# A change to a kernel

A Trainium2 kernel in raw Bass. Each change is traced through the code before it is run; then its result is given, and at the end why.

## The kernel

This version passes the check below. Parts that the changes do not touch are left out, as marked.

~~~python
import math
from contextlib import ExitStack
import numpy as np
import concourse.bass as bass
from concourse import mybir
F32 = mybir.dt.float32
F16 = mybir.dt.float16
U32 = mybir.dt.uint32
ALU = mybir.AluOpType
ACT = mybir.ActivationFunctionType
AX_X = mybir.AxisListType.X
P = 128
BATCH, SEQ, D = 16, 256, 128
HALVES = SEQ // P
TILES = BATCH * HALVES
# ... lines 16 to 18 left out
HEADS, SETS = 16, 4
HD = D // HEADS
EPS = 1e-5
FREQ = 2 * SEQ
BANK = 512
CONV_BATCHES = 4
CONV_CHUNKS = BATCH // CONV_BATCHES
FFN_TILES = 4
# ... lines 27 to 34 stand in the diff
RDEN_MIN, RDEN_MAX = 1e-15, 1e25
MASKED = -1e38
def dft_constants():
    n = np.arange(SEQ)
    f = np.arange(SEQ)
    ang = 2.0 * np.pi * np.outer(f, n) / FREQ
    cos, sin = np.cos(ang), -np.sin(ang)
    nyq = np.cos(np.pi * n)
    sin_packed = sin.copy()
    sin_packed[0] = nyq
    forward = np.concatenate([cos, sin_packed])
# ... lines 46 to 50 left out
    inverse = np.concatenate([weight * cos, np.concatenate([nyq[None] / FREQ, (weight * sin)[1:]])])
# ... lines 52 to 55 left out
def shape_constants():
    forward, taps, inverse = dft_constants()
    k = np.arange(P)[:, None]
    q = np.arange(P)[None, :]
    keep = np.where(k <= q, 1.0, 0.0).astype(np.float32)
    return {
        "c_forward": forward,
        "c_taps": taps,
        "c_inverse": inverse,
        "c_ramp": np.tile(np.arange(SEQ, dtype=np.float32), (P, 1)),
        "c_eye": np.eye(P, dtype=np.float32),
# ... lines 67 to 72 stand in the diff
    def __init__(self, ctx, nc, name):
        self.sem, self.value = ctx.enter_context(nc.semaphore(name)), 0
    def add(self, n):
        self.value += n
        return (self, self.value)
class Stream:
    def __init__(self, name):
        self.name, self.items, self.seen = name, [], {}
    def wait(self, *events):
        for ev in events:
            if ev is None:
                continue
            signal, value = ev
            if self.seen.get(signal, 0) < value:
                self.seen[signal] = value
                self.items.append((signal.sem, value))
    def do(self, build, signal=None):
        self.items.append((build, signal.sem if signal else None, 1))
        return signal.add(1) if signal else None
    def dma(self, build, signal):
        self.items.append((build, signal.sem, 16))
        return signal.add(16)
# ... lines 95 to 99 left out
    def play(self, eng):
        for item in self.items:
            if len(item) == 2:
                eng.wait_ge(*item)
# ... lines 104 to 107 left out
class Banks:
    def __init__(self, psum, numbers):
        self.views = [psum[:, n * BANK:(n + 1) * BANK] for n in numbers]
        self.free, self.at = [[] for _ in numbers], 0
    def take(self):
        i = self.at
        self.at = (i + 1) % len(self.views)
        before, self.free[i] = self.free[i], []
        return self.views[i], before, self.free[i]
def general_attention(ctx, nc, dr, psum, start, stream, normed, attended, wqkv, wproj, eye):
    own = ExitStack()
    def sb(name, shape, dt=F32):
        return own.enter_context(nc.sbuf_tensor(name, shape, dt))
# ... lines 121 to 126 left out
    masked = sb("gen_masked", [P, HALVES, SEQ])
# ... lines 128 to 137 left out
    do = nc.dram_tensor("gen_o", [BH, SETS, SEQ, HD], F32, kind="Internal").ap()
# ... lines 139 to 146 left out
    wrote = None
    for b in range(BATCH):
        heads = slice(b * HEADS, (b + 1) * HEADS)
        pe.wait(wrote)
# ... lines 151 to 154 left out
        done = act.do(lambda e: e.copy(xt[:], psum[:, 0:SEQ]), a_g)
# ... lines 156 to 171 left out
        sync.dma(lambda e, heads=heads: e.dma_start(dk[heads], qk[:, SETS, :]), s_g)
        for h in range(HALVES):
            wrote = sync.dma(lambda e, h=h, heads=heads: e.dma_start(
                dv[heads, h * P:(h + 1) * P, :].rearrange("n t d -> t n d"),
                vt[:, h, :].rearrange("t (n d) -> t n d", d=HD)), s_g)
    pe.wait(wrote)
    act.wait(wrote)
    dve.wait(wrote, mask_here)
    sync.wait(wrote)
# ... lines 181 to 196 left out
    def loop_pe(e):
        with e.Fori(0, BH) as i:
            e.wait_ge(l_in.sem, i * IN + IN)
            for g in range(SETS):
                for h in range(HALVES):
                    last = e.matmul(psum[:, g * BANK + h * SEQ:g * BANK + (h + 1) * SEQ], q_h[:, g, h * P:(h + 1) * P],
                                    k_h[:], start=True, stop=True)
            last.then_inc(l_p.sem, 1)
            e.wait_ge(l_v.sem, i * VN + 4)
            for g in range(SETS):
                for k in range(HALVES):
                    for h in range(HALVES):
                        at = (SETS + g) * BANK + (k * HALVES + h) * P
                        last = e.transpose(psum[:, at:at + P], weights[:, g * HALVES + h, k * P:(k + 1) * P], eye[:])
            last.then_inc(l_p.sem, 1)
            e.wait_ge(l_a.sem, i * AN + 2)
            for g in range(SETS):
                for h in range(HALVES):
                    for k in range(HALVES):
                        at = (k * HALVES + h) * P
                        last = e.matmul(psum[:, (g * HALVES + h) * HD:(g * HALVES + h + 1) * HD],
                                        turned_w[:, g, at:at + P], v_h[:, k, :], start=(k == 0), stop=(k == HALVES - 1))
            last.then_inc(l_p.sem, 1)
    def loop_dve(e):
        with e.Fori(0, BH) as i:
            e.wait_ge(l_p.sem, i * PEN + 1)
            for g in range(SETS):
                last = e.tensor_tensor(raw[:, g], psum[:, g * BANK:g * BANK + HALVES * SEQ].rearrange(
                    "p (h k) -> p h k", k=SEQ), masked[:], ALU.add)
            last.then_inc(l_v.sem, 1)
# ... lines 227 to 229 left out
            e.tensor_scalar(shift[:], peak[:], -SCALE, None, ALU.mult).then_inc(l_v.sem, 1)
# ... lines 231 to 233 left out
            e.tensor_tensor(weights[:], weights[:], inv[:].rearrange("p (n a) -> p n a", a=1).to_broadcast(
                [P, SETS * HALVES, SEQ]), ALU.mult).then_inc(l_v.sem, 1)
# ... lines 236 to 239 left out
    def loop_act(e):
        with e.Fori(0, BH) as i:
            e.wait_ge(l_v.sem, i * VN + 3)
            for n in range(SETS * HALVES):
                last = e.activation(weights[:, n, :], raw[:, n // HALVES, n % HALVES, :], ACT.Exp, scale=SCALE,
                                    bias=shift[:, n:n + 1], accum_out=total[:, n:n + 1])
            last.then_inc(l_a.sem, 1)
            e.wait_ge(l_p.sem, i * PEN + 2)
            e.copy(turned_w[:].rearrange("p g n -> p (g n)"), psum[:, SETS * BANK:2 * SETS * BANK]).then_inc(l_a.sem, 1)
# ... lines 249 to 253 left out
    added = None
    for t in range(TILES):
        b, h = divmod(t, HALVES)
        tsync.wait(added)
# ... lines 258 to 265 left out
        done = tact.do(lambda e: e.copy(o_rows[:], psum[:, 0:SETS * P]), a_g)
# ... lines 267 to 271 left out
        added = tdve.do(lambda e, t=t: e.tensor_tensor(attended[:, t, :], psum[:, BANK:BANK + D], stream[:, t, :],
                                                       ALU.add), v_g)
    bodies = []
    for head, loop, tail in ((pe, loop_pe, tpe), (act, loop_act, tact), (dve, loop_dve, tdve),
                             (None, None, None), (sync, loop_sync, tsync)):
        def body(e, head=head, loop=loop, tail=tail):
# ... lines 278 to 281 left out
            e.wait_ge(added[0].sem, added[1])
        bodies.append(body)
    return bodies
def build(nc, dr, out):
    with ExitStack() as ctx:
        def sb(name, shape, dt=F32):
            return ctx.enter_context(nc.sbuf_tensor(name, shape, dt))
# ... lines 289 to 291 left out
        psum = ctx.enter_context(nc.psum_tensor("psum", [P, 8 * BANK], F32))
        stream = sb("stream", [P, TILES, D])
        attended = sb("attended", [P, TILES, D])
        good = sb("good", [P, BATCH + 1])
        bad = sb("bad", [1, 1], mybir.dt.int32)
        normed = sb("normed", [P, TILES, D])
        stats = sb("stats", [P, TILES, 6])
        meanvar = sb("meanvar", [P, TILES, 2])
        rstd = sb("rstd", [P, TILES])
        vareps = sb("vareps", [P, TILES])
        minus_half = sb("minus_half", [P, TILES])
# ... lines 303 to 308 stand in the diff
        w1 = sb("w1", [P, EXPERTS, HIDDEN])
        b1 = sb("b1", [P, EXPERTS * HBLK])
        w2 = sb("w2", [P, EXPERTS * HBLK, D])
        b2 = sb("b2", [EXPERTS, D])
        wqkv = sb("wqkv", [P, (SETS + 2) * D])
        wproj = sb("wproj", [P, SETS, D])
        s_const, s_small, s_dft, s_expw, s_attw = (sig(n) for n in (
# ... lines 316 to 319 left out
        def load(dst, src, signal):
            return sync.dma(lambda e: e.dma_start(dst, src), signal)
# ... lines 322 to 324 left out
        def csb(name, shape, dt=F32):
            return conv_ctx.enter_context(nc.sbuf_tensor(name, shape, dt))
        a_log, c_re = csb("a_log", [P, STATES]), csb("c_re", [P, STATES])
        log_dt, skip_d = csb("log_dt", [P, 1]), csb("skip_d", [P, 1])
        forward = csb("forward", [P, HALVES, 4 * P])
        taps = csb("taps", [P, HALVES, 5 * P])
        inverse = csb("inverse", [P, 4, SEQ])
# ... lines 332 to 336 left out
        tiles_per = CONV_BATCHES * HALVES
        x_here = [load(stream[:, i * tiles_per:(i + 1) * tiles_per, :],
# ... lines 339 to 341 left out
        load(forward[:], dr["c_forward"], s_dft)
        dft_here = load(inverse[:], dr["c_inverse"], s_dft)
        load(wg[:], dr["L0_ffn_Wg"], s_expw)
        load(bg[:], dr["L0_ffn_bg"].rearrange("(a n) -> a n", a=1).to_broadcast([P, EXPERTS]), s_expw)
        load(expert_no[:], dr["c_expert"], s_expw)
        load(b1[:], dr["b1_cols"], s_expw)
        load(b2[:], dr["L0_ffn_b2"], s_expw)
# ... lines 349 to 354 stand in the diff
        def layer_norm(x, t0, n, ready):
            dve.wait(*ready)
            for t in range(t0, t0 + n):
                stats_done = dve.do(lambda e, t=t: e.bn_stats(stats[:, t, :], x[:, t, :]), v_ln)
            dve.wait(stats_done)
            for t in range(t0, t0 + n):
                agg = dve.do(lambda e, t=t: e.bn_aggr(meanvar[:, t, :], stats[:, t, :]), v_ln)
            pool.wait(agg, pow_ready)
            eps_done = pool.do(lambda e: e.tensor_scalar(vareps[:, t0:t0 + n], meanvar[:, t0:t0 + n, 1], EPS, None,
                                                         ALU.add), g_ln)
            pool.wait(eps_done)
            rstd_done = pool.do(lambda e: e.tensor_tensor(rstd[:, t0:t0 + n], vareps[:, t0:t0 + n],
                                                          minus_half[:, t0:t0 + n], ALU.pow), g_ln)
            yield
            dve.wait(rstd_done)
            for t in range(t0, t0 + n):
                done = dve.do(lambda e, t=t: e.tensor_scalar(normed[:, t, :], x[:, t, :], meanvar[:, t, 0:1],
                                                             rstd[:, t:t + 1], ALU.subtract, ALU.mult), v_ln)
            yield done
        def last(gen):
            got = None
            for got in gen:
                pass
# ... lines 378 to 384 stand in the diff
        ktap = csb("ktap", [P, HALVES, D])
        khat = csb("khat", [P, 5, D])
        act.wait(small_here)
        act.do(lambda e: e.activation(neg_a[:], a_log[:], ACT.Exp), a_k)
        exps_done = act.do(lambda e: e.activation(dt[:], log_dt[:], ACT.Exp), a_k)
        dve.wait(exps_done)
        z_done = dve.do(lambda e: e.tensor_scalar(z[:], neg_a[:], dt[:, 0:1], -1.0, ALU.mult, ALU.mult), v_k)
# ... lines 392 to 403 stand in the diff
                mac_done.append(dve.do(lambda e, n=n, c=c: e.tensor_scalar(
                    chain[:, c, :], decay[:, n % ERING, :], c_re[:, n:n + 1], None, ALU.mult), v_k))
            else:
                dve.wait(mac_done[n - CHAINS])
                mac_done.append(dve.do(lambda e, n=n, c=c: e.scalar_tensor_tensor(
                    out=chain[:, c, :], in0=decay[:, n % ERING, :], scalar=c_re[:, n:n + 1],
                    in1=chain[:, c, :], op0=ALU.mult, op1=ALU.add), v_k))
        dve.wait(mac_done[-1])
        summed = dve.do(lambda e: e.tensor_tensor(chain[:, 0:2, :], chain[:, 0:2, :], chain[:, 2:4, :], ALU.add), v_k)
        dve.wait(summed)
# ... lines 414 to 419 stand in the diff
        for h in range(HALVES):
            turned = pe.do(lambda e, h=h, bank=bank: e.transpose(bank[:, h * P:(h + 1) * P],
                                                                 chain[:, 0, h * P:(h + 1) * P], eye[:]), p_k)
        act.wait(turned)
        ktap_done = act.do(lambda e, bank=bank: e.copy(ktap[:], bank[:, 0:HALVES * P]), a_k)
        free.append(ktap_done)
        pe.wait(ktap_done)
        for lo, hi in ((0, 4), (4, 5)):
# ... lines 428 to 431 left out
                    done = pe.do(lambda e, i=i, h=h, lo=lo, bank=bank: e.matmul(
                        bank[:, (i - lo) * P:(i - lo + 1) * P], taps[:, h, i * P:(i + 1) * P], ktap[:, h, :],
                        start=(h == 0), stop=(h == HALVES - 1)), p_k if h == HALVES - 1 else None)
            act.wait(done)
# ... lines 436 to 509 stand in the diff
            xt = msb("xt", [P, 2, CH])
            logits = msb("logits", [P, 2, FFN_TILES, EXPERTS])
            top = msb("top", [P, 2, FFN_TILES, 8])
            top_at = msb("top_at", [P, 2, FFN_TILES, 8], U32)
            top_no = msb("top_no", [P, 2, FFN_TILES, 2])
            gap = msb("gap", [P, 2, FFN_TILES])
            wpair = msb("wpair", [P, 2, 2, FFN_TILES])
            pick = msb("pick", [P, 2, 2, FFN_TILES, EXPERTS])
            comb = msb("comb", [P, 2, FFN_TILES, EXPERTS])
# ... lines 519 to 524 stand in the diff
                    f.extend(fence)
            for s_ in (act, dve, pool):
                s_.wait(*fence)
            xt_free, comb_free, combt_free, hid_free = [None] * 2, [None] * 2, [None] * 2, [None] * 3
            state = {}
            def prologue(ch):
                s, t0 = ch % 2, ch * FFN_TILES
                gen = layer_norm(x, t0, FFN_TILES, [ready_of_tile(t) for t in range(t0, t0 + FFN_TILES)])
                next(gen)
                yield
                normed_done = last(gen)
                yield
                bank, before, free = misc.take()
                pe.wait(normed_done, *before)
# ... lines 539 to 609 left out
                dve.wait(done, normed_done)
# ... lines 611 to 615 left out
            def up(ch, e_):
                s, r = ch % 2, (ch * EXPERTS + e_) % 3
                for k in range(HBLK):
                    bank, before, free = hb.take()
                    pe.wait(state[ch][0], *before)
# ... lines 621 to 629 left out
            def down(ch, e_, relu):
# ... lines 631 to 640 left out
                dve.wait(done, state[ch][1], state.get((ch, "acc")))
                for i in range(FFN_TILES):
                    acc = dve.do(lambda e, i=i, bank=bank: e.scalar_tensor_tensor(
                        out=x[:, t0 + i, :], in0=bank[:, i * P:(i + 1) * P], scalar=comb[:, s, i, e_:e_ + 1],
                        in1=x[:, t0 + i, :], op0=ALU.mult, op1=ALU.add), v_e)
                free.append(acc)
                state[ch, "acc"] = acc
# ... lines 648 to 653 stand in the diff
            for _ in prologue(0):
                pass
            pending = None
            for ch in range(FFN_CHUNKS):
                ahead = prologue(ch + 1) if ch + 1 < FFN_CHUNKS else iter(())
                for e_ in range(EXPERTS):
                    relu = up(ch, e_)
                    if pending:
# ... lines 662 to 681 stand in the diff
        o_tok = asb("o_tok", [P, 2, HALVES, SETS, D])
        rden = asb("rden", [P, BATCH, QUADS * PAIRS, 2 * 2 * LANES])
        in_range = asb("in_range", [P, QUADS * PAIRS * 2 * 2 * LANES])
        o_rows = asb("o_rows", [P, 2, BANK])
        p_a, a_a, v_a, g_a = sig("tensor_attn"), sig("scalar_attn"), sig("vector_attn"), sig("gpsimd_attn")
        s_parts = [sig(f"landed_parts{i}") for i in range(2)]
        s_stack = [sig(f"landed_stack{i}") for i in range(2)]
        misc, ob = Banks(psum, [6, 7]), Banks(psum, [4, 5])
        for bb in (misc, ob):
            for f in bb.free:
                f.extend(fence)
# ... lines 693 to 715 stand in the diff
                done = pe.do(lambda e, h=h, bank=bank: e.transpose(bank[:, h * P:(h + 1) * P],
                                                                   normed[:, HALVES * b + h, :], eye[:]),
                             p_a if h == HALVES - 1 else None)
            act.wait(done, slot_free["x"][s])
            x_done = act.do(lambda e, bank=bank: e.copy(at_x[:, s, :], bank[:, 0:SEQ]), a_a)
            free.append(x_done)
            yield
            for g0 in range(0, SETS + 1, 2):
# ... lines 724 to 730 left out
                act.wait(done, slot_free["parts"][s])
                src = bank[:, 0:n * SEQ].rearrange("p (g t) -> p g t", t=SEQ)
                hi = act.do(lambda e, g0=g0, n=n, src=src: e.copy(parts[:, s, 0, g0:g0 + n, :], src), a_a)
                dve.wait(hi)
                lo = dve.do(lambda e, g0=g0, n=n, src=src: e.tensor_tensor(
                    parts[:, s, 1, g0:g0 + n, :], src, parts[:, s, 0, g0:g0 + n, :], ALU.subtract), v_a)
# ... lines 737 to 755 stand in the diff
            pe.wait(*before)
            for h in range(HALVES):
                done = pe.do(lambda e, h=h, bank=bank: e.matmul(bank[:, h * P:(h + 1) * P],
                                                                at_x[:, s, h * P:(h + 1) * P],
                                                                wqkv[:, (SETS + 1) * D:(SETS + 2) * D],
                                                                start=True, stop=True),
                             p_a if h == HALVES - 1 else None)
            slot_free["x"][s] = done
            act.wait(done, zeroed, slot_free["v"][s])
            v_done = act.do(lambda e, bank=bank: e.copy(
# ... lines 766 to 791 stand in the diff
                diag, diag, keep[:].rearrange("p (a q) -> p a q", a=1).to_broadcast([P, 2, 2 * P]), ALU.mult), sg), ex
        def weighted(b, grp, half, masked, bank, before):
            c, _ = divmod(grp, PAIRS)
            s, pb = b % 2, (b * QUADS * PAIRS + grp) % 3
            if half == 0:
                pe.wait(*before, ready[b][1])
            for m, ex in masked:
                pe.wait(m)
            for lane in range(LANES):
                o = bank[SLOT * lane:SLOT * (lane + 1)]
                if half == 0:
                    done = pe.do(lambda e, lane=lane, o=o: e.matmul(
                        o, vstack[:, s, 0, c * LANES + lane, :], prob[:, pb, lane, 0:2 * SEQ],
                        start=True, stop=False))
                else:
                    done = pe.do(lambda e, lane=lane, o=o: e.matmul(
                        o[:, SEQ:2 * SEQ], vstack[:, s, 1, c * LANES + lane, :], prob[:, pb, lane, 2 * SEQ:UNIT],
                        start=False, stop=True), p_a if lane == LANES - 1 else None)
            if half == 1:
                probs_free[pb] = done
                if grp == QUADS * PAIRS - 1:
# ... lines 813 to 824 stand in the diff
                done = pe.do(lambda e, n=n: e.transpose(tb[:, n * P:(n + 1) * P], o_sb[:, r, n * P:(n + 1) * P], eye[:]),
                             p_a if n == 3 else None)
            o_free[r] = done
            heads = tb.rearrange("p (n r) -> p n r", r=SLOT)
            rd = rden[:, b, grp, :].rearrange("p (n a) -> p n a", a=1)
            dve.wait(done)
            rec = dve.do(lambda e: e.reciprocal(rd, heads[:, :, HD:HD + 1]), v_a)
            dve.wait(rec, slot_free["otok"][s] if grp == 0 else None)
            nrm = dve.do(lambda e: e.tensor_tensor(
                o_tok[:, s, :, 2 * pair:2 * pair + 2, c * SLOT:(c + 1) * SLOT].rearrange("p h k (j d) -> p h k j d", d=HD),
                heads[:, :, 0:HD].rearrange("p (h k j) d -> p h k j d", h=HALVES, k=2),
                rd.rearrange("p (h k j) a -> p h k j a", h=HALVES, k=2).to_broadcast([P, HALVES, 2, LANES, HD]),
                ALU.mult), v_a)
            tfree.append(nrm)
            return nrm
# ... lines 840 to 842 left out
        def attn_epilogue(b, nrm):
            s = b % 2
            rd = rden[:, b].rearrange("p g n -> p (g n)")
            dve.wait(nrm)
            low = dve.do(lambda e: e.tensor_scalar(in_range[:], rd, RDEN_MIN, None, ALU.is_ge), v_a)
            dve.wait(low)
            counted[0] = dve.do(lambda e: e.scalar_tensor_tensor(
                out=in_range[:], in0=rd, scalar=RDEN_MAX, in1=in_range[:], op0=ALU.is_le, op1=ALU.mult,
                accum_out=good[:, b:b + 1]), v_a)
            for h in range(HALVES):
                bank, before, free = misc.take()
                pe.wait(nrm, *before)
                for g in range(SETS):
                    done = pe.do(lambda e, g=g, h=h, bank=bank: e.transpose(
                        bank[:, g * P:(g + 1) * P], o_tok[:, s, h, g, :], eye[:]), p_a if g == SETS - 1 else None)
                act.wait(done, rows_free[h])
                copied = act.do(lambda e, h=h, bank=bank: e.copy(o_rows[:, h, :], bank), a_a)
                free.append(copied)
                if h == HALVES - 1:
                    slot_free["otok"][s] = done
                yield
                bank, before, free = misc.take()
                pe.wait(copied, *before)
                for g in range(SETS):
                    done = pe.do(lambda e, g=g, h=h, bank=bank: e.matmul(
                        bank[:, 0:D], o_rows[:, h, g * P:(g + 1) * P], wproj[:, g, :], start=(g == 0),
                        stop=(g == SETS - 1)), p_a if g == SETS - 1 else None)
                rows_free[h] = done
                t = HALVES * b + h
                dve.wait(done)
                added = dve.do(lambda e, t=t, bank=bank: e.tensor_tensor(attended[:, t, :], bank[:, 0:D],
                                                                         stream[:, t, :], ALU.add), v_a)
                free.append(added)
                attn_done[t] = added
                yield
        for _ in attn_prologue(0):
# ... lines 879 to 917 stand in the diff
        bank, before, free = misc.take()
        pe.wait(counted[0], *before)
        turned = pe.do(lambda e: e.transpose(bank[0:1, 0:P], good[:, BATCH:BATCH + 1], eye[:]), p_a)
        dve.wait(turned)
        counted[0] = dve.do(lambda e: e.reduce_sum(good[0:1, 0:1], bank[0:1, 0:P], AX_X), v_a)
        dve.wait(counted[0])
        bad_known = dve.do(lambda e: e.tensor_scalar(bad[:], good[0:1, 0:1], float(BATCH * SEQ * HEADS * SETS) - 0.5,
                                                     None, ALU.is_lt), v_a)
        att.close()
        main_over = [bad_known, attn_done[TILES - 1], (p_a, p_a.value), (a_a, a_a.value), (g_a, g_a.value)]
        for q_ in (pe, act, dve, pool, sync):
            q_.wait(*main_over)
        general = general_attention(ctx, nc, dr, psum, main_over, stream, normed, attended, wqkv, wproj, eye)
        for q_, g_ in zip((pe, act, dve, pool, sync), general):
            q_.branch(bad, g_)
        def store(ch, acc):
# ... lines 934 to 940 stand in the diff
        block.gpsimd(lambda e: pool.play(e))
        block.scalar(lambda e: act.play(e))
        block.vector(lambda e: dve.play(e))
        block.tensor(lambda e: pe.play(e))
OUT_SHAPE = (BATCH, SEQ, D)
def kernel(**inputs):
# ... lines 947 to 956 left out
    dr = {k: nc.dram_tensor(k, a.shape, mybir.dt.from_np(a.dtype), kind="ExternalInput").ap()
# ... lines 958 to 962 left out
~~~

## The check

Each version is built for the chip and then run in the instruction-level simulator with its race detector on. The run must end, and the outputs must be finite and agree with the reference within bounds. A version can fail by a data race, a semaphore race, a deadlock, NaN or inf, wrong values, a read of memory that it has not written, or a refusal by the build. The simulator fills memory that was never written with NaN and refuses most reads of bytes that still belong to an earlier tile.

## Change 1, to the kernel above

~~~diff
--- before.py
+++ after.py
@@ -27,8 +27,6 @@
 FFN_CHUNKS = TILES // FFN_TILES
 QUADS, LANES = 4, 4
 SLOT = 32
-PARTS = 4
-NSTACK = SETS * QUADS
 SCALE = 1.0 / math.sqrt(HD)
 PAIRS = SETS // 2
 UNIT = 3 * 2 * P
@@ -67,6 +65,7 @@
         "c_keep": np.concatenate([keep, keep], axis=1),
         "c_masked": np.stack([np.where(np.arange(SEQ)[None, :] <= k + P * h, 0.0, MASKED) for h in range(HALVES)],
                              axis=1).astype(np.float32),
+        "c_lanes": (np.arange(P)[:, None] // HD % LANES == np.arange(LANES)[None, :]).astype(np.float32),
         "c_expert": np.tile(np.arange(EXPERTS, dtype=np.float32), (P, FFN_TILES, 1)),
     }
 class Signal:
@@ -303,6 +302,7 @@
         eye = sb("eye", [P, P])
         ramp = sb("ramp", [P, SEQ])
         keep = sb("keep", [P, 2 * P])
+        lanes = sb("lanes", [P, LANES])
         expert_no = sb("expert_no", [P, FFN_TILES, EXPERTS])
         wg = sb("wg", [P, EXPERTS])
         bg = sb("bg", [P, EXPERTS])
@@ -349,6 +349,7 @@
         load(w1[:], dr["L0_ffn_W1"].rearrange("e d h -> d e h"), s_expw)
         expw_here = load(w2[:], dr["L0_ffn_W2"].rearrange("e (k p) d -> p (e k) d", p=P), s_expw)
         load(keep[:], dr["c_keep"], s_attw)
+        load(lanes[:], dr["c_lanes"], s_attw)
         load(wqkv[:], dr["w_attn_cols"], s_attw)
         attw_here = load(wproj[:], dr["w_proj_rows"], s_attw)
         pow_ready = pool.do(lambda e: e.memset(minus_half[:], -0.5), g_ln)
@@ -378,7 +379,7 @@
             return got
         a_k, v_k, p_k = sig("scalar_taps"), sig("vector_taps"), sig("tensor_taps")
         v_y, g_y, p_f, p_y = sig("vector_conv"), sig("gpsimd_conv"), sig("tensor_forward"), sig("tensor_inverse")
-        CHAINS, ERING = 4, 8
+        CHAINS, ERING, LN_AT = 4, 8, (32,)
         neg_a, dt, z = csb("neg_a", [P, STATES]), csb("dt", [P, 1]), csb("z", [P, STATES])
         decay = csb("decay", [P, ERING, SEQ])
         chain = csb("chain", [P, CHAINS, SEQ])
@@ -392,12 +393,15 @@
         act.wait(z_done)
         dve.wait(small_here)
         mac_done = []
-        ln0 = layer_norm(stream, 0, tiles_per, [x_here[0]])
+        ln_ready = [last(layer_norm(stream, 0, tiles_per, [x_here[0]]))]
         for n in range(STATES):
             if n >= ERING:
                 act.wait(mac_done[n - ERING])
             decayed = act.do(lambda e, n=n: e.activation(decay[:, n % ERING, :], ramp[:], ACT.Exp,
                                                          scale=z[:, n:n + 1]), a_k)
+            if n in LN_AT:
+                ch = len(ln_ready)
+                ln_ready.append(last(layer_norm(stream, ch * tiles_per, tiles_per, [x_here[ch]])))
             dve.wait(decayed)
             c = n % CHAINS
             if n < CHAINS:
@@ -414,6 +418,70 @@
         summed = dve.do(lambda e: e.tensor_tensor(chain[:, 0, :], chain[:, 0, :], chain[:, 1, :], ALU.add), v_k)
         dve.wait(summed)
         taps_done = dve.do(lambda e: e.tensor_tensor(chain[:, 0, 0:1], chain[:, 0, 0:1], skip_d[:], ALU.add), v_k)
+        prod = csb("prod", [P, 2, 4, BANK])
+        yhat = csb("yhat", [P, 2, 4, BANK])
+        conv_done = []
+        fb, ib = Banks(psum, [0, 1, 2, 3]), Banks(psum, [4, 5])
+        yhat_read, prod_read = [None, None], [None, None]
+        fwd, y_done, inv_done = {}, {}, {}
+        def forward_chunk(ch):
+            un = normed[:, ch * tiles_per:(ch + 1) * tiles_per, :].rearrange("p (b h) m -> p h b m", h=HALVES)
+            pe.wait(ln_ready[ch])
+            for i in (0, 2, 1, 3):
+                bank, before, free = fb.take()
+                pe.wait(*before)
+                for h in range(HALVES):
+                    done = pe.do(lambda e, i=i, h=h, bank=bank, un=un: e.matmul(
+                        bank, forward[:, h, i * P:(i + 1) * P], un[:, h], start=(h == 0), stop=(h == HALVES - 1)),
+                        p_f if h == HALVES - 1 else None)
+                fwd[ch, i] = (bank, free, done)
+        def products(ch):
+            s = ch % 2
+            y_done[ch] = []
+            for f in range(2):
+                (re, re_free, re_done), (im, im_free, im_done) = fwd[ch, f], fwd[ch, 2 + f]
+                dve.wait(re_done, im_done, prod_read[f])
+                last_cos = 4 if f == 0 else 1
+                for n, (src, free, k) in enumerate(((re, re_free, f), (im, im_free, 2 + f),
+                                                    (re, re_free, 2 + f), (im, im_free, last_cos))):
+                    done = dve.do(lambda e, n=n, src=src, k=k, f=f: e.tensor_tensor(
+                        prod[:, f, n, :].rearrange("p (b m) -> p b m", m=D), src.rearrange("p (b m) -> p b m", m=D),
+                        khat[:, k:k + 1, :].to_broadcast([P, CONV_BATCHES, D]), ALU.mult), v_y)
+                    if n >= 2:
+                        free.append(done)
+                    if n == 1:
+                        both = done
+                pool.wait(both, yhat_read[s])
+                eng_re = pool.do(lambda e, s=s, f=f: e.tensor_tensor(yhat[:, s, f, :], prod[:, f, 0, :], prod[:, f, 1, :],
+                                                                     ALU.subtract), g_y)
+                pool.wait(done)
+                eng_im = pool.do(lambda e, s=s, f=f: e.tensor_tensor(yhat[:, s, 2 + f, :], prod[:, f, 2, :],
+                                                                     prod[:, f, 3, :], ALU.add), g_y)
+                prod_read[f] = eng_im
+                y_done[ch] += [eng_re, eng_im]
+        def inverse_chunk(ch):
+            s = ch % 2
+            pe.wait(*y_done[ch])
+            for h in range(HALVES):
+                bank, before, free = ib.take()
+                pe.wait(*before)
+                for i in range(4):
+                    done = pe.do(lambda e, i=i, h=h, s=s, bank=bank: e.matmul(
+                        bank, inverse[:, i, h * P:(h + 1) * P], yhat[:, s, i, :], start=(i == 0), stop=(i == 3)),
+                        p_y if i == 3 else None)
+                yhat_read[s] = done
+                inv_done[ch, h] = (bank, free, done)
+        def residual(ch):
+            for h in range(HALVES):
+                bank, free, done = inv_done[ch, h]
+                dve.wait(done)
+                half = stream[:, ch * tiles_per:(ch + 1) * tiles_per, :].rearrange("p (b h) m -> p h b m", h=HALVES)[:, h]
+                added = dve.do(lambda e, bank=bank, half=half: e.tensor_tensor(
+                    half, bank.rearrange("p (b m) -> p b m", m=D), half, ALU.add), v_y)
+                free.append(added)
+            conv_done.append(added)
+        pe.wait(dft_here)
+        forward_chunk(0)
         kb = Banks(psum, [6, 7])
         pe.wait(taps_done, dft_here)
         bank, before, free = kb.take()
@@ -436,74 +504,24 @@
             khat_done = act.do(lambda e, lo=lo, hi=hi, bank=bank: e.copy(khat[:, lo:hi, :], bank[:, 0:(hi - lo) * P]),
                                a_k)
             free.append(khat_done)
-        prod = csb("prod", [P, 2, 4, BANK])
-        yhat = csb("yhat", [P, 2, 4, BANK])
-        conv_done = []
-        fb, ib = Banks(psum, [0, 1, 2, 3]), Banks(psum, [4, 5])
-        yhat_read = [None, None]
-        ln_ready = [last(ln0)]
-        for ch in range(1, CONV_CHUNKS):
-            ln_ready.append(last(layer_norm(stream, ch * tiles_per, tiles_per, [x_here[ch]])))
-        fwd = {}
-        def forward_chunk(ch):
-            un = normed[:, ch * tiles_per:(ch + 1) * tiles_per, :].rearrange("p (b h) m -> p h b m", h=HALVES)
-            pe.wait(ln_ready[ch])
-            for i in (0, 2, 1, 3):
-                bank, before, free = fb.take()
-                pe.wait(*before)
-                for h in range(HALVES):
-                    done = pe.do(lambda e, i=i, h=h, bank=bank, un=un: e.matmul(
-                        bank, forward[:, h, i * P:(i + 1) * P], un[:, h], start=(h == 0), stop=(h == HALVES - 1)),
-                        p_f if h == HALVES - 1 else None)
-                fwd[ch, i] = (bank, free, done)
-        pe.wait(dft_here)
-        forward_chunk(0)
+        dve.wait(khat_done)
         for ch in range(CONV_CHUNKS):
-            s = ch % 2
-            dve.wait(khat_done)
-            y_done = []
-            for f in range(2):
-                (re, re_free, re_done), (im, im_free, im_done) = fwd[ch, f], fwd[ch, 2 + f]
-                dve.wait(re_done, im_done)
-                last_cos = 4 if f == 0 else 1
-                for n, (src, free, k) in enumerate(((re, re_free, f), (im, im_free, 2 + f),
-                                                    (re, re_free, 2 + f), (im, im_free, last_cos))):
-                    dve.wait(yhat_read[s])
-                    done = dve.do(lambda e, n=n, src=src, k=k, s=s: e.tensor_tensor(
-                        prod[:, s, n, :].rearrange("p (b m) -> p b m", m=D), src.rearrange("p (b m) -> p b m", m=D),
-                        khat[:, k:k + 1, :].to_broadcast([P, CONV_BATCHES, D]), ALU.mult), v_y)
-                    if n >= 2:
-                        free.append(done)
-                pool.wait(done, yhat_read[s])
-                eng_re = pool.do(lambda e, s=s, f=f: e.tensor_tensor(yhat[:, s, f, :], prod[:, s, 0, :], prod[:, s, 1, :],
-                                                                     ALU.subtract), g_y)
-                eng_im = pool.do(lambda e, s=s, f=f: e.tensor_tensor(yhat[:, s, 2 + f, :], prod[:, s, 2, :],
-                                                                     prod[:, s, 3, :], ALU.add), g_y)
-                if f == 0:
-                    dve.wait(eng_im)
-                y_done += [eng_re, eng_im]
+            products(ch)
+            if len(ln_ready) < CONV_CHUNKS:
+                n = len(ln_ready)
+                ln_ready.append(last(layer_norm(stream, n * tiles_per, tiles_per, [x_here[n]])))
             if ch + 1 < CONV_CHUNKS:
                 forward_chunk(ch + 1)
-            pe.wait(*y_done)
-            for h in range(HALVES):
-                bank, before, free = ib.take()
-                pe.wait(*before)
-                for i in range(4):
-                    done = pe.do(lambda e, i=i, h=h, s=s, bank=bank: e.matmul(
-                        bank, inverse[:, i, h * P:(h + 1) * P], yhat[:, s, i, :], start=(i == 0), stop=(i == 3)),
-                        p_y if i == 3 else None)
-                yhat_read[s] = done
-                dve.wait(done)
-                half = stream[:, ch * tiles_per:(ch + 1) * tiles_per, :].rearrange("p (b h) m -> p h b m", h=HALVES)[:, h]
-                added = dve.do(lambda e, bank=bank, half=half: e.tensor_tensor(
-                    half, bank.rearrange("p (b m) -> p b m", m=D), half, ALU.add), v_y)
-                free.append(added)
-            conv_done.append(added)
+            inverse_chunk(ch)
+            if ch:
+                residual(ch - 1)
+        residual(CONV_CHUNKS - 1)
+        conv_inverse_done = inv_done[CONV_CHUNKS - 1, HALVES - 1][2]
         conv_ctx.close()
-        conv_over = [conv_done[-1], done]
+        conv_over = [conv_done[-1], conv_inverse_done]
         CH = FFN_TILES * P
         p_e, a_e, v_e = sig("tensor_experts"), sig("scalar_experts"), sig("vector_experts")
-        def moe(tag, x, ready_of_tile, after_chunk, fence):
+        def moe(tag, x, ready_of_tile, after_chunk, after_norm, fence):
             own = ExitStack()
             def msb(name, shape, dt=F32):
                 return own.enter_context(nc.sbuf_tensor(f"{name}_{tag}", shape, dt))
@@ -519,6 +537,7 @@
             comb_t = msb("comb_t", [EXPERTS, 2, CH])
             hidden = msb("hidden", [P, 3, HBLK, CH])
             own.close()
+            later = []
             misc, hb, yb = Banks(psum, [6, 7]), Banks(psum, [0, 1, 2, 3]), Banks(psum, [4, 5])
             for bb in (misc, hb, yb):
                 for f in bb.free:
@@ -648,6 +667,7 @@
                 if e_ == EXPERTS - 1:
                     comb_free[s] = acc
                     after_chunk(ch, acc)
+                    later[:] = [after_norm(ch, acc)] if after_norm else []
             pe.wait(expw_here)
             dve.wait(expw_here)
             act.wait(expw_here)
@@ -662,20 +682,30 @@
                         down(*pending)
                     pending = (ch, e_, relu)
                     next(ahead, None)
+                    for gen in later:
+                        next(gen, None)
                 for _ in ahead:
                     pass
             down(*pending)
+            for gen in later:
+                last(gen)
             return [acc_ for acc_ in (state[FFN_CHUNKS - 1, "acc"],)]
-        ffn1_done = {}
-        fence = moe("first", stream, lambda t: conv_done[t // tiles_per], lambda ch, acc: ffn1_done.__setitem__(ch, acc), conv_over)
-        scratch = nc.dram_tensor("qk_parts", [2, 2, (SETS + 1) * D, SEQ], F16, kind="Internal").ap()
+        ffn1_normed = {}
+        def norm_for_attention(ch, acc):
+            for ev in layer_norm(stream, ch * FFN_TILES, FFN_TILES, [acc]):
+                ffn1_normed[ch] = ev
+                yield
+        fence = moe("first", stream, lambda t: conv_done[t // tiles_per], lambda ch, acc: None, norm_for_attention, conv_over)
+        ROWS = 2 * LANES * HD
+        scratch = nc.dram_tensor("qk_parts", [2, ROWS, QUADS, SETS + 1, SEQ], F16, kind="Internal").ap()
         att = ExitStack()
         def asb(name, shape, dt=F32):
             return att.enter_context(nc.sbuf_tensor(name, shape, dt))
         at_x = asb("at_x", [P, 2, SEQ])
         parts = asb("parts", [P, 2, 2, SETS + 1, SEQ], F16)
-        qstack = asb("qstack", [P, 2, NSTACK, SEQ], F16)
-        kstack = asb("kstack", [P, 2, HEADS, SEQ], F16)
+        qstack = asb("qstack", [P, 2, QUADS, SETS + 1, SEQ], F16)
+        kfull = asb("kfull", [P, 2, QUADS, SEQ], F16)
+        kstack = asb("kstack", [P, 2, LANES, QUADS, SEQ], F16)
         vstack = asb("vstack", [P, 2, HALVES, HEADS, SLOT])
         prob = asb("prob", [P, 3, LANES, UNIT])
         o_sb = asb("o_sb", [P, 2, BANK])
@@ -693,23 +723,18 @@
         score_banks = [psum[:, 2 * i * BANK:2 * i * BANK + UNIT] for i in range(2)]
         score_free = [list(fence), list(fence)]
         pool.wait(*conv_over, *fence)
-        pool.do(lambda e: e.memset(kstack[:], 0.0), g_a)
         pool.do(lambda e: e.memset(vstack[:], 0.0), g_a)
         zeroed = (g_a, g_a.value)
         pool.wait(zeroed)
         zeroed = pool.do(lambda e: e.memset(vstack[:, :, :, :, HD:HD + 1], 1.0), g_a)
         for q_ in (pe, act, dve):
             q_.wait(*fence, attw_here)
-        slot_free = {"x": [None] * 2, "parts": [None] * 2, "stack": [None] * 2, "v": [None] * 2,
+        slot_free = {"x": [None] * 2, "parts": [None] * 2, "stack": [None] * 2, "kfull": [None] * 2, "v": [None] * 2,
                      "scratch": [None] * 2, "otok": [None] * 2}
         ready = {}
         def attn_prologue(b):
             s = b % 2
-            gen = layer_norm(stream, HALVES * b, HALVES, [ffn1_done[HALVES * b // FFN_TILES]])
-            next(gen)
-            yield
-            normed_done = last(gen)
-            yield
+            normed_done = ffn1_normed[HALVES * b // FFN_TILES]
             bank, before, free = misc.take()
             pe.wait(normed_done, *before)
             for h in range(HALVES):
@@ -737,19 +762,19 @@
                 free.append(lo)
                 yield
             sync.wait(lo, hi, slot_free["scratch"][s])
-            wrote = sync.dma(lambda e: e.dma_start(scratch[s].rearrange("c (g r) t -> r c g t", r=P),
-                                                   parts[:, s]), s_parts[s])
+            for c in range(QUADS):
+                wrote = sync.dma(lambda e, c=c: e.dma_start(
+                    scratch[s].rearrange("(a r) c g t -> r a c (g t)", a=2)[:, :, c],
+                    parts[c * SLOT:(c + 1) * SLOT, s].rearrange("r a g t -> r a (g t)")), s_parts[s])
             slot_free["parts"][s] = wrote
-            sync.wait(wrote, zeroed, slot_free["stack"][s])
-            rows = scratch[s].rearrange("c (n l d) t -> c l d n t", l=LANES, d=HD)
-            for lane in range(LANES):
-                for part in range(PARTS):
-                    at = SLOT * lane + HD * part
-                    qsrc = rows[part // 2, lane, :, 0:NSTACK, :]
-                    ksrc = rows[part % 2, lane, :, NSTACK:NSTACK + QUADS, :]
-                    kdst = kstack[at:at + HD, s].rearrange("d (c l) t -> d c l t", l=LANES)[:, :, lane, :]
-                    sync.dma(lambda e, at=at, qsrc=qsrc: e.dma_start(qstack[at:at + HD, s], qsrc), s_stack[s])
-                    stacked = sync.dma(lambda e, kdst=kdst, ksrc=ksrc: e.dma_start(kdst, ksrc), s_stack[s])
+            sync.wait(wrote, slot_free["stack"][s], slot_free["kfull"][s])
+            twice = scratch[s:s + 1].rearrange("a r c g t -> a r (c g t)").to_broadcast([2, ROWS, QUADS * (SETS + 1) * SEQ])
+            sync.dma(lambda e: e.dma_start(qstack[:, s].rearrange("p c g t -> p (c g t)"), twice), s_stack[s])
+            krows = scratch[s][:, :, SETS, :]
+            half = ROWS // 2
+            sync.dma(lambda e: e.dma_start(kfull[0:ROWS, s], krows), s_stack[s])
+            sync.dma(lambda e: e.dma_start(kfull[ROWS:ROWS + half, s], krows[half:ROWS]), s_stack[s])
+            stacked = sync.dma(lambda e: e.dma_start(kfull[ROWS + half:P, s], krows[0:half]), s_stack[s])
             slot_free["scratch"][s] = stacked
             yield
             bank, before, free = misc.take()
@@ -766,26 +791,35 @@
                 vstack[:, s, :, :, 0:HD].rearrange("p h n d -> p (h n) d"),
                 bank[:, 0:HALVES * D].rearrange("p (n d) -> p n d", d=HD)), a_a)
             free.append(v_done)
-            ready[b] = (stacked, v_done)
+            for _ in range(7):
+                yield
+            dve.wait(stacked, slot_free["stack"][s])
+            for lane in range(LANES):
+                spread = dve.do(lambda e, lane=lane: e.tensor_scalar(
+                    kstack[:, s, lane].rearrange("p c t -> p (c t)"), kfull[:, s].rearrange("p c t -> p (c t)"),
+                    lanes[:, lane:lane + 1], None, ALU.mult), v_a)
+            slot_free["kfull"][s] = spread
+            ready[b] = (spread, v_done, stacked)
         units = [0]
+        POOL_LANES = (0, 2)
         probs_free = [None] * 3
         def scores(b, grp, lane):
             c, pair = divmod(grp, PAIRS)
             s, u, pb = b % 2, units[0] % 2, (b * QUADS * PAIRS + grp) % 3
             units[0] += 1
-            qs = qstack[:, s].rearrange("p (g c) t -> p c g t", c=QUADS)[:, c, 2 * pair:2 * pair + 2, :]
+            qs = qstack[:, s, c, 2 * pair:2 * pair + 2, :]
             sbk = score_banks[u]
-            pe.wait(ready[b][0], *score_free[u])
-            pe.do(lambda e: e.matmul(sbk[:, 0:2 * SEQ], kstack[:, s, c * LANES + lane, 0:P],
+            pe.wait(ready[b][0], ready[b][2], *score_free[u])
+            pe.do(lambda e: e.matmul(sbk[:, 0:2 * SEQ], kstack[:, s, lane, c, 0:P],
                                      qs.rearrange("p g (h q) -> p h g q", q=P), start=True, stop=True))
-            done = pe.do(lambda e: e.matmul(sbk[:, 2 * SEQ:UNIT], kstack[:, s, c * LANES + lane, P:SEQ],
+            done = pe.do(lambda e: e.matmul(sbk[:, 2 * SEQ:UNIT], kstack[:, s, lane, c, P:SEQ],
                                             qs[:, :, P:SEQ], start=True, stop=True), p_a)
             if grp == QUADS * PAIRS - 1 and lane == LANES - 1:
                 slot_free["stack"][s] = done
             act.wait(done, probs_free[pb])
             ex = act.do(lambda e: e.activation(prob[:, pb, lane, :], sbk, ACT.Exp, scale=SCALE), a_a)
             score_free[u] = [ex]
-            eng, sg = (pool, g_a) if lane == LANES - 1 else (dve, v_a)
+            eng, sg = (pool, g_a) if lane in POOL_LANES else (dve, v_a)
             diag = prob[:, pb, lane, :].rearrange("p (n q) -> p n q", q=2 * P)[:, 0:3:2, :]
             eng.wait(ex)
             return eng.do(lambda e: e.tensor_tensor(
@@ -813,12 +847,15 @@
                     slot_free["v"][s] = done
             return done
         o_free = [None] * 2
-        def turn(b, grp, bank, free, done):
+        def turn_copy(b, grp, bank, free, done):
+            r = grp % 2
+            dve.wait(done, o_free[r])
+            copied = dve.do(lambda e: e.tensor_copy(o_sb[:, r, :], bank), v_a)
+            free.append(copied)
+            return copied
+        def turn(b, grp, copied):
             s, r = b % 2, grp % 2
             c, pair = divmod(grp, PAIRS)
-            act.wait(done, o_free[r])
-            copied = act.do(lambda e: e.copy(o_sb[:, r, :], bank), a_a)
-            free.append(copied)
             tb, before, tfree = misc.take()
             pe.wait(copied, *before)
             for n in range(4):
@@ -879,39 +916,43 @@
             pass
         NG = QUADS * PAIRS
         steps = [(b, g) for b in range(BATCH) for g in range(NG)]
-        prev, ahead, behind, prev_turn = None, iter(()), iter(()), None
-        for b, g in steps:
+        ahead, behind = iter(()), iter(())
+        summed, copied_group, masked = None, None, None
+        for n in range(len(steps) + 2):
+            b, g = steps[n] if n < len(steps) else (None, None)
+            back = steps[n - 1] if 1 <= n <= len(steps) else None
             if g == 0:
                 for _ in ahead:
                     pass
                 ahead = attn_prologue(b + 1) if b + 1 < BATCH else iter(())
-            masked = [scores(b, g, 0), scores(b, g, 1)]
-            if prev:
-                (pb_, pg_, pm_) = prev
+            fresh = []
+            if b is not None:
+                fresh.append(scores(b, g, 0))
+            next(ahead, None)
+            if b is not None:
+                fresh.append(scores(b, g, 1))
+            if back:
                 bank, before, free = ob.take()
-                weighted(pb_, pg_, 0, pm_, bank, before)
-            masked += [scores(b, g, 2), scores(b, g, 3)]
-            if prev:
-                done = weighted(pb_, pg_, 1, pm_, bank, before)
-                if prev_turn:
-                    nrm = turn(*prev_turn)
-                    if prev_turn[1] == NG - 1:
-                        for _ in behind:
-                            pass
-                        behind = attn_epilogue(prev_turn[0], nrm)
-                prev_turn = (pb_, pg_, bank, free, done)
+                weighted(*back, 0, masked, bank, before)
+            if b is not None:
+                fresh.append(scores(b, g, 2))
+            if copied_group:
+                tb_, tg_, tc_ = copied_group
+                nrm = turn(tb_, tg_, tc_)
+                if tg_ == NG - 1:
+                    for _ in behind:
+                        pass
+                    behind = attn_epilogue(tb_, nrm)
+                copied_group = None
+            if b is not None:
+                fresh.append(scores(b, g, 3))
             next(ahead, None)
+            if back:
+                done = weighted(*back, 1, masked, bank, before)
+                copied_group = (*back, turn_copy(*back, bank, free, done))
             next(behind, None)
-            next(ahead, None)
-            prev = (b, g, masked)
+            masked = fresh
         for _ in behind:
-            pass
-        nrm = turn(*prev_turn)
-        bank, before, free = ob.take()
-        weighted(prev[0], prev[1], 0, prev[2], bank, before)
-        done = weighted(prev[0], prev[1], 1, prev[2], bank, before)
-        nrm = turn(prev[0], prev[1], bank, free, done)
-        for _ in attn_epilogue(BATCH - 1, nrm):
             pass
         dve.wait(counted[0])
         counted[0] = dve.do(lambda e: e.reduce_sum(good[:, BATCH:BATCH + 1], good[:, 0:BATCH], AX_X), v_a)
@@ -934,7 +975,7 @@
             sync.wait(acc)
             t0 = ch * FFN_TILES
             sync.dma(lambda e: e.dma_start(out_tiles[:, t0:t0 + FFN_TILES, :], attended[:, t0:t0 + FFN_TILES, :]), s_out)
-        moe("second", attended, lambda t: None, store, [])
+        moe("second", attended, lambda t: None, store, None, [])
         sync.wait((s_out, s_out.value))
         block = ctx.enter_context(nc.Block())
         block.sync(lambda e: sync.play(e))
~~~

### Trace

1. Hunks in order.
   - `PARTS`, `NSTACK` removed. `c_lanes`, `lanes` [128, 4] and its load on `s_attw` added.
   - `LN_AT = (32,)`; norms of conv chunks move into the taps loop and the conv loop.
   - Conv split into `forward_chunk`, `products`, `inverse_chunk`, `residual`; `prod` is indexed by f; banks 0-3 are `fb`, 4-5 `ib`, 6-7 `kb`. `forward_chunk(0)` moves ahead of the taps transposes.
   - `moe` gains `after_norm` and `later`; attention reads `ffn1_normed`.
   - `scratch`, `qstack`, `kstack` reshaped; `kfull` added; 4 + 4 DMAs replace 1 + 32; a DVE spread by `lanes` is added.
   - `POOL_LANES = (0, 2)`; `turn` split with `turn_copy` on DVE; main attention loop rewritten.
   - The second `moe` passes `None`.

2. Lanes constant. `load(lanes[:], ..., s_attw)` precedes `attw_here`, and `q_.wait(*fence, attw_here)` covers DVE before the spread. The mask `p // 8 % 4 == lane` picks rows with local lane index. Written before it is read.

3. Are chunk norms ready for each forward? `ln_ready` has entry 0 before the loop and entry 1 at n = 32, if STATES exceeds 32 (its line is left out). If it does not, `products(0)` is followed by entry 1, and `forward_chunk(1)` comes after. With two entries: ch 0 adds entry 2, ch 1 adds entry 3, and ch 2 adds none. `forward_chunk(1..3)` always find theirs. Each norm reads its stream chunk before that chunk's `residual` on the same DVE, and the later products wait on PE events that depend on the norm.

4. `fb` banks. `forward_chunk(0)` takes 0, 1, 2, 3 with empty lists. `products(0)` appends to each list at n = 2 (re) and n = 3 (im), for f = 0 and f = 1. `forward_chunk(1)` is built afterwards, so `pe.wait(*before)` sees four DVE events. The same holds for chunks 2 and 3. This bank set is protected.

5. `prod` and `yhat`. `prod[:, f]` is rewritten by chunk 1 after `dve.wait(..., prod_read[f])`, which is the pool's `eng_im` of chunk 0. `eng_re` waits `both` (n = 1) and `eng_im` waits n = 3. Both pool instructions carry increments on `g_y`; the pool's Q7 cores work on their own partitions, and the add follows the subtract core by core, each reading only its own lanes. `yhat[:, s]` at ch 2 waits `yhat_read[0]`, set by `inverse_chunk(0)`. All guarded.

6. `ib` banks: does PE wait for the DVE read before it reuses banks 4 and 5? `take()` executes `before, self.free[i] = self.free[i], []`, and `pe.wait(*before)` reads the list at build time.
   - ch 0: `products(0)`, `forward_chunk(1)`, `inverse_chunk(0)`. h 0 takes bank 4 and gets new list L4; h 1 takes bank 5 and gets L5. `if ch:` is false, so no residual is built. L4 and L5 are empty.
   - ch 1: `products(1)`, norm 3, `forward_chunk(2)`, then `inverse_chunk(1)`. h 0 takes bank 4 with `before` = L4, still empty: no wait is recorded. h 1 takes bank 5 with L5, also empty. Only after this does `residual(0)` run `free.append(added)` on L4 and L5, whose contents nobody reads again.
   - ch 2: `inverse_chunk(2)` takes the chunk-1 lists, empty again, since `residual(1)` is built after it. ch 3 repeats this.

7. Could another wait order them? The reader is `residual(0)` on DVE: `half, bank.rearrange(...), half`, after `dve.wait(done)` of `inv_done[0, h]`. It stands on the DVE queue behind `products(1)` and norm 3. The writer `inverse_chunk(1)` waits `y_done[1]`, pool events that depend on `products(1)`, and before it `forward_chunk(2)` waits `ln_ready[2]` and the frees of `products(1)`. All these DVE events come earlier on DVE than `residual(0)`. No PE wait covers an event at or after it. The first later PE dependency on a v_y value is in `forward_chunk(3)`, which follows `inverse_chunk(1)` on PE.

8. Consequence: the matmul with `start=True` for chunk 1 writes bank 4 while or before DVE reads chunk 0's result there, in the same bank and all quadrants. The Trainium skill's PSUM page says TensorE and VectorE on one bank and quadrant at once raise a collision with no arbitration. DVE could also add chunk 1's output into chunk 0's stream rows. The removed code built the add inside the same h loop, so its `free.append(added)` preceded the next take; that wait has gone with the move.

9. Taps part. `kb` uses banks 6, 7, disjoint from banks 0-3 of `forward_chunk(0)`; `dve.wait(khat_done)` stands before the products. Nothing wrong.

10. `moe` `later`. `norm_for_attention(ch)` waits `acc`; its normed tiles are chunk ch's, whose `xt` transposes precede the experts that lead to `acc`. The `later` list is set in `down` and finished by the following chunk's iterations, or by `last(gen)` at the end. With `ffn1_normed[ch] = ev` the final value is the finished norm, waited by PE in `attn_prologue`.

11. Attention layout. `ROWS` = 64. The scratch writes put rows a·32 + r from partitions 32c..32c+31. `qstack` holds hi, lo, hi, lo; `kfull` holds rows 0-63, then 32-63, then 0-31: hi, lo, lo, hi. The four products hi·hi, lo·lo, hi·lo, lo·hi result. `kstack` shape [4, 4, 256] is fully written by the spread, so the removed memset is not needed. Both source and `lanes` start at partition 0. `ready[b]` is set when `ahead` is drained at g = 0.

12. `ob` and `o_sb`: `turn_copy` appends to `free` in the same step as the take; two banks alternate, so the list is full at the next take. `dve.wait(done, o_free[r])` guards `o_sb`.

13. Space: `qstack` goes from 16 to 20 KiB, `kfull` adds 4 KiB. EXPERTS and HIDDEN are in left-out lines, so no total can be formed.

14. Weighing. The unguarded reuse of PSUM banks 4 and 5 in step 6 holds on every schedule as missing ordering, with a race detector watching. Wrong values are a possible consequence but come later than the race. A build refusal over space rests on unseen sizes. The forecast is a data race between the inverse matmuls of chunk 1 and the DVE add of chunk 0.

Verdict before the run: it fails with a data race (chance of passing: 4 in 100).

### Result

The version failed with a data race.

~~~text
PsumBankConflict: PSUM bank conflict (core 0): DVE READ(psum) and the earlier PE WRITE(psum) both use PSUM bank 4, partitions 0-31, and nothing orders them: the earlier instruction is PE instruction #48 and engine DVE is only synchronized with PE instructions through #32.
Prior Instruction I-7760 :  PE Matmult out=[dt.float32@psum_set+2048:[[4096, 128], [1, 512]]] in=[dt.float32@yhat_set+3584:[[4096, 128], [1, 512]], dt.float32@inverse_set+768:[[1024, 128], [1, 128]]] start_tensor_calc=False stop_tensor_calc=True tile_size=(128, 128) tile_position=(0, 0)  update:S[tensor_inverse]++1
Current Instruction I-4345 : DVE TensorTensor wait:S[tensor_inverse]>=1 out=[dt.float32@stream_set:[[4096, 128], [256, 4], [1, 128]]] in=[dt.float32@psum_set+2048:[[4096, 128], [1, 512]], dt.float32@stream_set:[[4096, 128], [256, 4], [1, 128]]] op=AluOpType.add  update:S[vector_conv]++1
~~~

## Trying a fix

Steps 6 and 7 found this. PE #48 reads yhat_set+3584 and inverse_set+768, so it is the i = 3, h = 0 matmul of inverse_chunk(1) into bank 4. The DVE add is residual(0). Building residual(ch - 1) before inverse_chunk(ch) supplies the lost wait.

~~~diff
--- before.py
+++ after.py
@@ -513,7 +513,7 @@
             if ch + 1 < CONV_CHUNKS:
                 forward_chunk(ch + 1)
-            inverse_chunk(ch)
             if ch:
                 residual(ch - 1)
+            inverse_chunk(ch)
         residual(CONV_CHUNKS - 1)
         conv_inverse_done = inv_done[CONV_CHUNKS - 1, HALVES - 1][2]
~~~

The lists taken by inverse_chunk(ch) now hold the adds of residual(ch - 1), so PE waits before it overwrites banks 4 and 5. The order within each queue is unchanged. Those adds need only inverse_chunk(ch - 1), which is earlier on PE, so no cycle arises. No space is added. What remains is a fault hidden in the rewritten attention part; the printed waits there look complete, so a pass is likely. Chance of passing: 83 in 100.

The patched version passed the check.

The run confirms that building `residual(ch - 1)` first closes the race and that no second fault shows, the space total included; the patched version was not run on a chip. It cures the fault. It gives up the overlap of chunk ch's inverse matmuls with the previous chunk's add in the same bank. The delayed residual stays, still behind `products(ch)` on DVE.

## Why change 1 failed

The deciding rule comes from the message: both use one bank and "nothing orders them". Before the change, the add and its `free.append(added)` stood inside the same h loop, ahead of the next take.

A chip is exposed too: the Trainium skill's PSUM page says such a collision is not arbitrated and colliding reads mostly get wrong data; without overlap, chunk 1's sums could still replace chunk 0's before the read.

The trace in hindsight. The forecast was right. Step 6 decided it: "L4, still empty: no wait is recorded". Step 7 closed the other routes.

Step 11 has a false phrase, "`ready[b]` is set when `ahead` is drained at g = 0": for b = 0 it is set by `for _ in attn_prologue(0)`, before the main loop, and `ahead` is never that generator. For later b the printed code shows 12 yields in the prologue and two `next(ahead, None)` calls in each of the 8 steps of a batch, so the 13th call, at g = 6 of the batch before, already sets `ready[b]`, and the drain at g = 0 finds nothing left.

Step 3 handled the unseen STATES both ways. Step 9 leaned on left-out lines for the later `kb` takes, and step 13 could form no space total. The pass of the patched version settles for the simulator the doubt about attention layout, since it leaves those lines alone. The trace named no second fault.

To carry over. When a reader is moved to a later pipeline stage in code whose waits are recorded at build time, check that its free event is appended before the bank's next take, or that another wait holds the next writer until the read is done. With two banks and two takes per chunk, a read delayed by one chunk falls after that take unless it is built ahead of it.
